# A change to a kernel

A Trainium2 kernel in raw Bass. Each change is traced through the code before it is run; then its result is given, and at the end why.

## The inputs

From the reference program:

~~~python
kernel_name = 'mk_flamingo_gated_d2_seqx_r4_18d514'
~~~

The reference program's inputs, by name, type and shape:

~~~text
x: float32 [16, 100, 256]
ctx_1024: float32 [16, 361, 256]
_lenS2: int32 [16]
mask_BxSxS2_bk1: bool [16, 100, 361]
g_xattn: float32 [2]
g_ffn: float32 [2]
L0_xattn_Wq: float32 [256, 256]
L0_xattn_bq: float32 [256]
L0_xattn_Wk: float32 [256, 256]
L0_xattn_bk: float32 [256]
L0_xattn_Wv: float32 [256, 256]
L0_xattn_bv: float32 [256]
L0_xattn_Wo: float32 [256, 256]
L0_xattn_bo: float32 [256]
L0_ffn_gate_w: float32 [256, 16]
L0_ffn_gate_b: float32 [16]
L0_ffn_ew1: float32 [16, 256, 512]
L0_ffn_ew3: float32 [16, 256, 512]
L0_ffn_ew2: float32 [16, 512, 256]
L0_ffn_sw1: float32 [2, 256, 512]
L0_ffn_sw3: float32 [2, 256, 512]
L0_ffn_sw2: float32 [2, 512, 256]
L1_xattn_Wq: float32 [256, 1024]
L1_xattn_Wk: float32 [256, 1024]
L1_xattn_Wv: float32 [256, 1024]
L1_xattn_Wo: float32 [1024, 256]
L1_xattn_q_norm_w: float32 [64]
L1_xattn_k_norm_w: float32 [64]
L1_ffn_router_w: float32 [8, 256]
L1_ffn_router_b: float32 [8]
L1_ffn_w1: float32 [8, 1024, 256]
L1_ffn_b1: float32 [8, 1024]
L1_ffn_w2: float32 [8, 256, 1024]
L1_ffn_b2: float32 [8, 256]
L1_ffn_ln_w: float32 [256]
L1_ffn_ln_b: float32 [256]
~~~

## The kernel

This version passes the check below. Parts that the changes do not touch are left out, as marked.

~~~python
from contextlib import ExitStack
import concourse.bass as bass
from concourse import mybir
ALU = mybir.AluOpType
ACT = mybir.ActivationFunctionType
AX = mybir.AxisListType
F32 = mybir.dt.float32
BF16 = mybir.dt.bfloat16
I32 = mybir.dt.int32
U8 = mybir.dt.uint8
P = 128
B, S, D = 16, 100, 256
N = B * S
KD = D // P
KEYS = 361
KEY_TILES = [(0, 128), (128, 128), (256, KEYS - 256)]
HEADS = 16
LN_EPS, RMS_EPS, LAST_EPS = 1e-5, 1e-5, 1e-12
CREDIT = 1
MASKED = 1e18
BIG = 1e30
E0, FF0, SHARED = 16, 512, 2
CAP0 = -(-N * 2 // E0 * 5 // 4)
# ... lines 24 to 26 left out
NBLK1 = (2 * N + E1 * (BLK1 - 1)) // BLK1
MAXB1 = -(-N // BLK1)
class Steps:
    def __init__(self, eng, sem, base=0):
        self.eng, self.sem, self.base, self.n = eng, sem, base, 0
    def then(self, ins):
        self.n += 1
        ins.then_inc(self.sem, 1)
        self.eng.wait_ge(self.sem, self.base + self.n)
# ... lines 36 to 39 left out
class Core:
    def __init__(self, nc, ctx, ins, out):
        self.nc, self.ins, self.out = nc, ins, out
        def sb(name, shape, dt=F32):
            return ctx.enter_context(nc.sbuf_tensor(name, shape, dt))
        self.x = sb("x_tokens", [S, B, D])
        self.xn = None
        self.xnT = sb("x_normed_T", [P, KD, N])
        self.ident = sb("identity", [P, P])
        self.ones = sb("ones", [P, P])
        self.tri = sb("tri_before", [P, P])
        self.gates = sb("gates", [P, 4])
        self.half = sb("minus_half", [P, 64])
# ... lines 53 to 59 stand in the diff
        self.sems, self.all_sems = [], []
    def __enter__(self):
        return self
    def __exit__(self, *a):
        self.nc.clear_and_free_semaphores(self.all_sems)
        self.nc.all_engine_barrier()
        return self.ctx.__exit__(*a)
    def sb(self, name, shape, dt=F32):
        return self.ctx.enter_context(self.nc.sbuf_tensor(f"{self.name}_{name}", shape, dt))
    def ps(self, name, shape=(P, 512), dt=F32):
        return self.ctx.enter_context(self.nc.psum_tensor(f"{self.name}_{name}", list(shape), dt))
    def sem(self, name):
        s = self.plain(name)
        self.sems.append(s)
        return s
# ... lines 75 to 78 left out
    def credit(self, sems=None):
        with self.nc.Block() as block:
            @block.sync
            def _(sync):
                for s in sems or self.sems:
                    sync.sem_inc(s, CREDIT)
def setup_phase(core):
    nc = core.nc
    with Phase(core, "setup") as ph:
        zeros = ph.sb("zeros", [P, D])
        g_raw = ph.sb("g_raw", [P, 4])
        loaded, cleared = ph.sem("loaded"), ph.sem("cleared")
        zeros_ready, blanks, shapes = ph.sem("zeros_ready"), ph.sem("blanks"), ph.sem("shapes")
        gates_ready = ph.sem("gates_ready")
        with nc.Block() as block:
            @block.sync
            def _(sync):
                sync.dma_start(core.x[:], core.ins["x"].rearrange("b s d -> s b d")).then_inc(loaded, 16)
                for j, g in enumerate(("g_xattn", "g_ffn")):
                    sync.dma_start(g_raw[:, 2 * j:2 * j + 2], core.ins[g].partition_broadcast(P)).then_inc(loaded, 16)
                sync.wait_ge(zeros_ready, 1)
                sync.dma_start(core.result0[E0 * CAP0:], zeros[:]).then_inc(cleared, 16)
                sync.wait_ge(cleared, 16)
                sync.wait_ge(loaded, 48)
            @block.gpsimd
            def _(pool):
                pool.memset(core.ident[:], 0.0).then_inc(blanks, 1)
                pool.memset(core.tri[:], 0.0).then_inc(blanks, 1)
                pool.memset(core.ones[:], 1.0).then_inc(blanks, 1)
                pool.memset(core.half[:], -0.5).then_inc(blanks, 1)
                pool.wait_ge(blanks, 4)
                pool.affine_select(out=core.ident[:], in_=core.ident[:], compare_op=ALU.not_equal, fill=1.0,
                                   base=0, pattern=[[-1, P]], channel_multiplier=1).then_inc(shapes, 1)
                pool.affine_select(out=core.tri[:], in_=core.tri[:], compare_op=ALU.is_ge, fill=1.0,
                                   base=0, pattern=[[-1, P]], channel_multiplier=1).then_inc(shapes, 1)
                pool.wait_ge(shapes, 2)
            @block.vector
            def _(dve):
                nc.vector.memset(zeros[:], 0.0).then_inc(zeros_ready, 1)
            @block.scalar
            def _(act):
                act.wait_ge(loaded, 48)
                nc.scalar.activation(core.gates[:], g_raw[:], ACT.Tanh).then_inc(gates_ready, 1)
                act.wait_ge(gates_ready, 1)
def norm_phase(core, name, router=None):
    nc = core.nc
    with Phase(core, name) as ph:
# ... lines 126 to 128 left out
        stage = ph.sb("stage", [S, 2, D])
        turned = ph.sb("turned", [P, 2, KD, S])
        psT = [ph.ps(f"psT{j}") for j in range(2)]
        psL = [ph.ps(f"psL{j}") for j in range(2)]
        stats_done, moments, rstd_ready = ph.sem("stats_done"), ph.sem("moments"), ph.sem("rstd_ready")
        normed, turned_ps, copied = ph.sem("normed"), ph.sem("turned_ps"), ph.sem("copied")
        scored, scores_copied, w_loaded = ph.sem("scored"), ph.sem("scores_copied"), ph.sem("w_loaded")
        pool_steps, kept = ph.sem("pool_steps"), ph.sem("kept")
# ... lines 137 to 141 left out
        ph.credit()
        with nc.Block() as block:
            if router:
                @block.sync
                def _(sync):
                    sync.dma_start(w_sb[:], w_dram.rearrange("(k p) e -> p k e", p=P)).then_inc(w_loaded, 16)
                    if b_dram is not None:
                        sync.dma_start(b_sb[:], b_dram.partition_broadcast(S)).then_inc(w_loaded, 16)
            @block.vector
            def _(dve):
                with dve.Fori(0, B) as i:
# ... lines 153 to 158 left out
                step.then(nc.vector.tensor_tensor(t0, me, mo, ALU.subtract))
# ... lines 160 to 163 left out
                with dve.Fori(0, B // 2) as j:
                    for q in range(2):
# ... lines 166 to 168 left out
                        nc.vector.tensor_scalar(stage[:, q, :], core.x[:, 2 * j + q, :], work[:, 0, bass.ds(2 * j + q, 1)],
                                                work[:, 1, bass.ds(2 * j + q, 1)], ALU.subtract, ALU.mult).then_inc(normed, 1)
# ... lines 171 to 179 left out
            def _(pool):
                step = Steps(pool, pool_steps, CREDIT)
                pool.wait_ge(moments, CREDIT + 6)
                step.then(pool.tensor_scalar(t1, t1, LN_EPS, None, ALU.add))
                pool.tensor_tensor(rstd, t1, core.half[0:S, 0:B], ALU.pow).then_inc(rstd_ready, 1)
            @block.tensor
            def _(pe):
                if router:
                    pe.wait_ge(w_loaded, CREDIT + (32 if b_dram is not None else 16))
                with pe.Fori(0, B // 2) as j:
                    for q in range(2):
                        pe.wait_ge(normed, CREDIT + 2 * j + q + 1)
                        pe.wait_ge(copied, CREDIT + 2 * j)
                        for k in range(KD):
                            last = nc.tensor.transpose(psT[q][:, k * S:(k + 1) * S], stage[:, q, k * P:(k + 1) * P],
                                                       core.ident[0:S, 0:S])
                        last.then_inc(turned_ps, 1)
                    if router:
                        for q in range(2):
                            pe.wait_ge(copied, CREDIT + 2 * j + q + 1)
                            pe.wait_ge(scores_copied, CREDIT + 2 * j)
                            for k in range(KD):
                                last = nc.tensor.matmul(psL[q][0:S, 0:E], turned[:, q, k, :], w_sb[:, k, :],
                                                        start=k == 0, stop=k == KD - 1)
                            last.then_inc(scored, 1)
            @block.scalar
            def _(act):
                with act.Fori(0, B // 2) as j:
                    for q in range(2):
                        if core.xn is not None:
                            act.wait_ge(normed, CREDIT + 2 * j + q + 1)
                            nc.scalar.copy(core.xn[:, 2 * j + q, :], stage[:, q, :]).then_inc(kept, 1)
                    for q in range(2):
                        act.wait_ge(turned_ps, CREDIT + 2 * j + q + 1)
                        if router:
                            act.wait_ge(scored, CREDIT + 2 * j)
                        src = psT[q][:, 0:KD * S].rearrange("p (k s) -> p k s", k=KD)
                        nc.scalar.copy(core.xnT[:, :, bass.ds((2 * j + q) * S, S)], src)
                        nc.scalar.copy(turned[:, q, :, :], src).then_inc(copied, 1)
# ... lines 219 to 234 left out
def attention_phase(core, layer):
    nc, ins = core.nc, core.ins
    pre = f"L{layer}_xattn_"
    DH = 16 if layer == 0 else 64
    W = HEADS * DH
    WC = W // P
    HALVES = max(1, W // 512)
    HW = min(W, 512)
# ... lines 243 to 257 left out
    with Phase(core, f"attn{layer}") as ph:
        R = mybir.dt.float32r
        wq = ph.sb("wq", [P, KD, W])
        wk, wv = ([ph.sb(f"{n}_{part}", [P, KD, W], R) for part in ("high", "low")] for n in ("wk", "wv"))
        wo = ph.sb("wo", [P, WC, D])
        ctx_raw = ph.sb("ctx_raw", [P, KD, KEYS])
        ctxT = [[ph.sb(f"ctxT{q}_{part}", [P, KD, EVEN], R) for part in ("high", "low")] for q in range(2)]
# ... lines 265 to 279 left out
        psP = [ph.ps(f"psP{j}") for j in range(2)]
# ... lines 281 to 287 left out
        (w_in, w_split, split_high, loaded, ctx_in, ctx_split, ctx_free, mask_in, piece_ready, piece_taken,
         off_ready, scored, masked_ready, probs_ready, probs_turned, probsT_ready, head_done,
         inv_ready, o_scaled, o_ready, y_ready, x_steps, cleared, const_steps, ints_ready,
         sync_passed, pool_passed, mask_passed, blank) = map(ph.sem, names)
        if layer == 0:
            stage = ph.sb("stage", [P, 4, W])
# ... lines 294 to 297 left out
            queries_ready, copies_ready = ph.sem("queries_ready"), ph.sem("copies_ready")
            consts, XS = 6, 2
        else:
            raw = ph.sb("raw", [P, 4, W])
            stage = raw
# ... lines 303 to 309 left out
            summed, rms_steps, scaled, xq_ready = map(ph.sem, ("summed", "rms_steps", "scaled", "xq_ready"))
# ... lines 311 to 320 left out
        with nc.Block() as block:
            @block.sync
            def _(sync):
                for n, name in enumerate(("Wk", "Wv")):
                    sync.dma_start(stage[:, 2 * n:2 * n + 2, :], ins[pre + name].rearrange("(k p) n -> p k n", p=P)).then_inc(w_in, 16)
# ... lines 326 to 341 left out
                with sync.Fori(1, B) as i:
                    sync.wait_ge(ctx_split, CREDIT + 2 * i)
                    sync.sem_inc(sync_passed, 1)
                    sync.dma_start(ctx_raw[:], ins["ctx_1024"][bass.ds(i, 1)].rearrange("b (k p) n -> p (b k) n", p=P)).then_inc(ctx_in, 16)
                    if layer == 0:
                        sync.wait_ge(off_ready, CREDIT + i)
                        sync.sem_inc(sync_passed, 1)
                        sync.dma_start(raw_mask[:], ins["mask_BxSxS2_bk1"][bass.ds(i, 1)].rearrange("b s n -> (b s) n")).then_inc(mask_in, 16)
            @block.tensor
            def _(pe):
                def piece(count, kind, b, q):
                    n, bank = count.next()
                    ps = psP[bank]
                    pe.wait_ge(piece_taken, count.one_before_last(n))
# ... lines 356 to 372 left out
                    elif kind[0] in "kv":
                        _, t, a = kind
                        k0, rows = KEY_TILES[t]
# ... lines 376 to 401 left out
                def step(b, q, following):
                    count = pieces_of(b, q)
# ... lines 404 to 416 left out
                    def values(h):
                        if h == 0:
                            pe.wait_ge(piece_taken, CREDIT + count.base + HALVES)
# ... lines 420 to 426 left out
                    pe.wait_ge(piece_taken, CREDIT + count.base - (HALVES + HALVES + 1 + HALVES if not isinstance(b, int) or b else 2 * HALVES))
# ... lines 428 to 448 left out
                    turned = count.base + count.n
# ... lines 450 to 456 left out
                count = Count()
# ... lines 458 to 461 left out
            def _(act):
                def take(count, kind, b, q):
                    n, bank = count.next()
                    ps = psP[bank]
                    act.wait_ge(piece_ready, CREDIT + n + 1)
                    copy = nc.scalar.copy
# ... lines 468 to 478 left out
                    elif kind[0] in "qk":
                        t = 0 if kind[0] == "q" else 1 + kind[1]
                        a = kind[2]
                        rows = S if t == 0 else KEY_TILES[t - 1][1]
# ... lines 483 to 487 left out
                    elif kind[0] == "v":
                        _, t, a = kind
                        rows = KEY_TILES[t][1]
                        last = copy(v[q][0:rows, t, a * HW:(a + 1) * HW], ps[0:rows, 0:HW])
                    elif kind[0] == "tq":
                        for r in range(2):
                            last = nc.scalar.activation(qT[q][:, 4 * kind[1]:4 * kind[1] + 4, r, :],
                                                        ps[:, 0:4 * S].rearrange("p (c s) -> p c s", c=4), ACT.Identity,
                                                        scale=pick[:, r:r + 1])
                    elif kind[0] == "tk":
                        last = copy(kT[q][:, kind[1], :], ps[:, 0:KEYS])
                    elif kind[0] == "o":
                        a, m = kind[1], min(4, WC)
                        last = copy(oT[:, 4 * a:4 * a + m, :], ps[:, 0:m * S].rearrange("p (c s) -> p c s", c=m))
                    else:
                        act.wait_ge(x_steps, CREDIT + XS * b)
                        nc.scalar.mul(y[:], ps[0:S, 0:D], core.gates[0:S, layer:layer + 1]).then_inc(y_ready, 1)
# ... lines 505 to 508 left out
                def stand_queries(b, count):
                    nc.scalar.copy(xq[:], core.xnT[:, :, bass.ds(b * S, S)]).then_inc(xq_ready, 1)
                def step(b, q, following):
                    count = pieces_of(b, q)
                    first = b * HEADS
                    def exp(h):
# ... lines 515 to 518 left out
                        nc.scalar.activation(probs[:, h % 2, :], masked[:, h % 2, :], ACT.Exp, bias=least[:, h:h + 1],
                                             scale=-1.0, accum_out=total[:, h:h + 1]).then_inc(probs_ready, 1)
                    exp(0)
                    for h in range(HEADS):
                        if h + 1 < HEADS:
                            exp(h + 1)
                        if h == 0:
                            for kind in V3:
                                take(count, kind, b, q)
                            if layer == 1 and following is not None:
                                stand_queries(following, count)
                        if following is not None:
                            for kind in QK.get(h, ()):
                                take(count, kind, following, 1 - q)
                    if following is not None:
                        for kind in V1:
                            take(count, kind, following, 1 - q)
                    for a in range(HALVES):
                        take(count, ("o", a), b, q)
                    if following is not None:
                        for kind in V2:
                            take(count, kind, following, 1 - q)
                    take(count, ("out",), b, q)
                for n, w in enumerate((wk, wv)):
                    act.wait_ge(w_in, CREDIT + 16 * (n + 1))
                    nc.scalar.copy(w[0][:], stage[:, 2 * n:2 * n + 2, :]).then_inc(split_high, 1)
# ... lines 545 to 548 left out
                count = Count()
                for kind in [k for h in sorted(QK) for k in QK[h]] + V1 + V2:
                    take(count, kind, 0, 0)
                steps(act, step)
            @block.gpsimd
            def _(pool):
                def split(b, q):
# ... lines 556 to 562 left out
                    pool.tensor_tensor(ctxT[q][1][:, :, 0:KEYS], ctx_raw[:], ctxT[q][0][:, :, 0:KEYS].bitcast(F32), ALU.subtract).then_inc(ctx_split, 1)
# ... lines 564 to 569 left out
                def norms(b, q):
                    if layer == 0:
                        return copy_queries(b, q)
                    count = Steps(pool, rms_steps, CREDIT + 8 * b)
                    for t in range(4):
                        rows = S if t == 0 else KEY_TILES[t - 1][1]
                        pool.wait_ge(summed, CREDIT + 8 * b + 2 * t + 2)
                        pool.sem_inc(pool_passed, 1)
                        count.then(pool.tensor_scalar(rms[0:rows, t, :], sums[0:rows, t, :], 1.0 / DH, RMS_EPS, ALU.mult, ALU.add))
                        count.then(pool.tensor_tensor(rms[0:rows, t, :], rms[0:rows, t, :], core.half[0:rows, 0:HEADS], ALU.pow))
                def add_output(b):
                    pool.wait_ge(y_ready, CREDIT + b + 1)
                    pool.sem_inc(pool_passed, 1)
                    row = core.x[:, bass.ds(b, 1), :].rearrange("p a d -> p (a d)")
                    count = Steps(pool, x_steps, CREDIT + XS * b)
                    if layer == 0:
                        count.then(pool.tensor_tensor(row, row, bo[:], ALU.add))
# ... lines 587 to 606 left out
                with pool.Fori(0, B // 2 - 1) as i:
# ... lines 608 to 615 left out
            def _(dve):
                gate = core.gates[0:S, layer:layer + 1]
                for n, w in enumerate((wk, wv)):
                    dve.wait_ge(split_high, CREDIT + n + 1)
                    nc.vector.tensor_tensor(w[1][:], stage[:, 2 * n:2 * n + 2, :], w[0][:].bitcast(F32), ALU.subtract).then_inc(w_split, 2)
# ... lines 621 to 634 left out
                def sum_squares(b, t, a):
                    rows = S if t == 0 else KEY_TILES[t - 1][1]
# ... lines 637 to 641 left out
                    nc.vector.tensor_reduce(sums[0:rows, t, a * 8:(a + 1) * 8],
                                            square[0:rows, a, :].rearrange("p (h d) -> p h d", d=DH),
                                            AX.X, ALU.add).then_inc(summed, 1)
                def scale(b, t):
                    rows = S if t == 0 else KEY_TILES[t - 1][1]
                    dve.wait_ge(rms_steps, CREDIT + 8 * b + 2 * (t + 1))
                    heads = raw[0:rows, t, :].rearrange("p (h d) -> p h d", d=DH)
                    nc.vector.tensor_tensor(heads, heads, bcast(rms[0:rows, t, :], DH), ALU.mult).then_inc(scaled, 1)
                def step(b, q, following):
# ... lines 651 to 654 left out
                    else:
                        length = lens[:, b:b + 1] if isinstance(b, int) else lens[:, bass.ds(b, 1)]
# ... lines 657 to 685 left out
                    for a in range(HALVES):
                        nh = HW // DH
                        ins_ = nc.vector.tensor_tensor(o[:, a * HW:(a + 1) * HW].rearrange("p (h d) -> p h d", d=DH),
                                                       psO[0:S, a, 0:HW].rearrange("p (h d) -> p h d", d=DH),
                                                       bcast(inv[:, a * nh:(a + 1) * nh], DH), ALU.mult)
                        if layer == 0:
                            ins_.then_inc(o_scaled, 1)
                            dve.wait_ge(o_scaled, CREDIT + b + 1)
                            nc.vector.tensor_tensor(o[:], o[:], bv[:], ALU.add).then_inc(o_ready, 1)
                        else:
                            ins_.then_inc(o_ready, 1)
# ... lines 697 to 703 left out
def slot_shape(layer):
    return (HALF0, 2 * E0) if layer == 0 else (P, NBLK1 * BLK1 // P)
def route_phase(core, layer, logits, weights, slots, place, blocks=None):
    nc, ins = core.nc, core.ins
    E = E0 if layer == 0 else E1
    with Phase(core, f"route{layer}") as ph:
        sc, hot1, hot2, work = (ph.sb(n, [S, B, E]) for n in ("sc", "hot1", "hot2", "work"))
        rev, rev_i = ph.sb("rev", [P, E]), ph.sb("rev_i", [P, E], I32)
        top = ph.sb("top", [S, 8, B])
        m1, m2, r1, r2, t0, t1, t2, t3 = (top[:, k, :] for k in range(8))
        steps, ints, exped, asked_exp, loaded = (ph.sem(n) for n in ("steps", "ints", "exped", "asked_exp", "loaded"))
        counted, to_count = ph.sem("counted"), ph.sem("to_count")
# ... lines 716 to 729 stand in the diff
            tot = ph.sb("tot", [P, 3, B, E1])
            cnt = ph.sb("cnt", [P, 6, E1])
            jrow_i, jrow = ph.sb("jrow_i", [P, NBLK1], I32), ph.sb("jrow", [P, NBLK1])
            cmp = ph.sb("cmp", [P, NBLK1, E1])
# ... lines 734 to 736 left out
        with ExitStack() as first:
            psA, psB = (first.enter_context(nc.psum_tensor(f"route{layer}_{n}", [P, 512], F32)) for n in ("psA", "psB"))
            with nc.Block() as block:
                @block.sync
# ... lines 741 to 756 stand in the diff
                    if layer == 0:
                        pool.iota(trash_i[:], [[0, 1]], base=E0 * CAP0, channel_multiplier=1).then_inc(ints, 1)
                        pool.memset(before[:], 0.0).then_inc(blank, 1)
                        pool.wait_ge(blank, 1)
                        pool.affine_select(out=before[:], in_=before[:], compare_op=ALU.is_ge, fill=-1e-38,
                                           base=-N, pattern=[[1, 2 * N]], channel_multiplier=-1).then_inc(before_ready, 1)
                    else:
                        pool.iota(jrow_i[:], [[1, NBLK1]], base=0, channel_multiplier=0).then_inc(ints, 1)
                        pool.iota(row_i[:], [[0, 1]], base=0, channel_multiplier=1).then_inc(ints, 1)
                @block.scalar
                def _(act):
                    act.wait_ge(asked_exp, 1)
# ... lines 769 to 779 stand in the diff
                def _(pe):
                    pe.wait_ge(to_count, 1)
# ... lines 782 to 789 stand in the diff
                        nc.tensor.matmul(psA[0:S, 0:B * E1], core.tri[0:S, 0:S], a, start=True, stop=True)
                        last = nc.tensor.matmul(psB[:, 0:B * E1], core.ones[0:S, :], a, start=True, stop=True)
                    last.then_inc(counted, 1)
                @block.vector
                def _(dve):
# ... lines 795 to 799 left out
                    if layer == 0:
                        step.then(v.tensor_copy(trash[:], trash_i[:]))
                        step.then(v.tensor_reduce(m1, logits, AX.X, ALU.max))
                        v.tensor_tensor(work[:], logits, bcast(m1, E), ALU.subtract).then_inc(asked_exp, 1)
# ... lines 804 to 820 left out
                    if layer == 0:
                        for k, hot in enumerate((hot1, hot2)):
                            step.then(v.tensor_tensor(work[:], hot[:], logits, ALU.mult))
                            step.then(v.tensor_reduce(weights[:, k, :], work[:], AX.X, ALU.add))
                        step.then(v.tensor_tensor(sc[:], hot1[:], hot2[:], ALU.add))
# ... lines 826 to 831 stand in the diff
                        step.then(v.tensor_scalar(t2, t1, 1.0, None, ALU.add))
                        step.then(v.reciprocal(weights[:, 0, :], t2))
                        step.then(v.tensor_tensor(weights[:, 1, :], t1, weights[:, 0, :], ALU.mult))
                        v.tensor_tensor(work[:], hot1[:], hot2[:], ALU.add).then_inc(to_count, 1)
                        dve.wait_ge(counted, 1)
                        each = psB[:, 0:B * E1].rearrange("p (t e) -> p t e", e=E1)
                        inside = psA[0:S, 0:B * E1].rearrange("p (t e) -> p t e", e=E1)
# ... lines 839 to 844 left out
                        count, nb, c0, c1, start, base = (cnt[:, k, :] for k in range(6))
                        step.then(v.tensor_copy(count, tot[:, a, B - 1]))
                        step.then(v.tensor_tensor(tot[:, 2], tot[:, a], each, ALU.subtract))
                        step.then(v.tensor_scalar(nb, count, 0.0, None, ALU.is_gt))
                        for j in range(1, MAXB1):
                            step.then(v.scalar_tensor_tensor(nb, count, float(BLK1 * j), nb, ALU.is_gt, ALU.add))
# ... lines 851 to 855 left out
                        step.then(v.tensor_tensor(start, c0, nb, ALU.subtract))
# ... lines 857 to 859 left out
                        for k, hot in enumerate((hot1, hot2)):
# ... lines 861 to 863 left out
                            for j, (op, by) in enumerate(((ALU.bitwise_and, P - 1), (ALU.logical_shift_right, 7))):
# ... lines 865 to 867 left out
                        step.then(v.tensor_reduce(be[:, 0, :], cmp[:], AX.X, ALU.add))
                        step.then(v.tensor_scalar(be[:, 0, :], be[:, 0, :], float(E1 - 1), None, ALU.min))
                        step.then(v.tensor_scalar(be[:, 1, :], be[:, 0, :], float(P), row[:, 0:1], ALU.mult, ALU.add))
                        step.then(v.tensor_copy(blocks[:, 0, :], be[:, 1, :]))
                        step.then(v.tensor_copy(blocks[:, 1, :], be[:, 0, :]))
# ... lines 873 to 893 stand in the diff
            def _(dve):
# ... lines 895 to 906 stand in the diff
                    step.then(v.scalar_tensor_tensor(place[:, 0, k, :], t1, -float(HALF0), rank[:, k, :], ALU.mult, ALU.add))
                    step.then(v.scalar_tensor_tensor(t2, r, -2.0, t1, ALU.mult, ALU.add))
                    step.then(v.tensor_scalar(t3, rank[:, k, :], float(CAP0), 2.0 * E0, ALU.is_ge, ALU.mult))
                    step.then(v.scalar_tensor_tensor(place[:, 1, k, :], t2, 2.0 * E0, t3, ALU.add, ALU.add))
                    step.then(v.tensor_scalar(t0, r, -float(CAP0), float(E0 * CAP0), ALU.mult, ALU.add))
                    step.then(v.tensor_tensor(t0, t0, rank[:, k, :], ALU.add))
                    step.then(v.tensor_scalar(t1, rank[:, k, :], float(CAP0), None, ALU.is_lt))
                    step.then(v.tensor_scalar(t0, t0, trash[0:S, :], None, ALU.subtract))
# ... lines 915 to 918 left out
def invert_phase(core, layer, place, tokens):
    nc = core.nc
    LO, HI = slot_shape(layer)
    with Phase(core, f"invert{layer}") as ph:
# ... lines 923 to 925 left out
        psI = ph.ps("psI")
        ints, steps, hot_ready, found, stored = (ph.sem(n) for n in ("ints", "steps", "hot_ready", "found", "stored"))
        with nc.Block() as block:
            @block.sync
            def _(sync):
                sync.dma_start(core.rows.rearrange("(b s) d -> s b d", s=S), core.xn[:]).then_inc(stored, 16)
                sync.wait_ge(stored, 16)
            @block.gpsimd
            def _(pool):
                pool.iota(lo_i[:], [[1, P]], base=0, channel_multiplier=0).then_inc(ints, 1)
                pool.iota(id_i[:], [[S, B]], base=0, channel_multiplier=1).then_inc(ints, 1)
            @block.vector
            def _(dve):
                v = nc.vector
                step = Steps(dve, steps)
                dve.wait_ge(ints, 2)
                step.then(v.tensor_copy(lo_row[:], lo_i[:]))
                step.then(v.tensor_copy(ids[:], id_i[:]))
                lo, hi = (place[:, j].rearrange("p k t -> p (k t)") for j in range(2))
                v.tensor_tensor(hot_lo[:], spread(lo_row[:, 0:LO], 2 * B), bcast(lo, LO), ALU.is_equal).then_inc(hot_ready, 1)
                step.then(v.tensor_tensor(hot_hi[:], spread(lo_row[:, 0:HI], 2 * B), bcast(hi, HI), ALU.is_equal))
                for k in range(2):
                    h = hot_hi[:, k * B:(k + 1) * B, :]
                    v.tensor_tensor(h, h, bcast(ids[:], HI), ALU.mult).then_inc(hot_ready, 1)
                dve.wait_ge(found, 1)
                step.then(v.tensor_copy(tokens[0:LO, 0:HI], psI[0:LO, 0:HI]))
            @block.tensor
            def _(pe):
                pe.wait_ge(hot_ready, 3)
                for j in range(2 * B):
                    last = nc.tensor.matmul(psI[0:LO, 0:HI], hot_lo[:, j, :], hot_hi[:, j, :], start=j == 0, stop=j == 2 * B - 1)
                last.then_inc(found, 1)
def shared_phase(core, acc):
# ... lines 959 to 961 left out
    with Phase(core, "shared") as ph:
# ... lines 963 to 966 left out
        ps1, ps3, psY = ([ph.ps(f"{n}{j}") for j in range(2)] for n in ("ps1", "ps3", "psY"))
        loaded, both, silu, hidden, y_ready, y_taken = (ph.sem(n) for n in ("loaded", "both", "silu", "hidden", "y_ready", "y_taken"))
        ph.credit()
        with nc.Block() as block:
            @block.sync
            def _(sync):
                for s in range(SHARED):
                    sync.dma_start(w1[:, s], ins["L0_ffn_sw1"][s].rearrange("(k p) f -> p k f", p=P)).then_inc(loaded, 16)
                    sync.dma_start(w3[:, s], ins["L0_ffn_sw3"][s].rearrange("(k p) f -> p k f", p=P)).then_inc(loaded, 16)
                    sync.dma_start(w2[:, s], ins["L0_ffn_sw2"][s].rearrange("(k p) f -> p k f", p=P)).then_inc(loaded, 16)
            @block.tensor
            def _(pe):
                pe.wait_ge(loaded, CREDIT + 16 * 3 * SHARED)
                with pe.Fori(0, B // Q) as i:
                    for j in range(NH):
                        s, f = divmod(j, FC)
                        pe.wait_ge(hidden, CREDIT + i * NH + max(j - 1, 0))
                        for w, ps in ((w1, ps1), (w3, ps3)):
                            for k in range(KD):
                                last = nc.tensor.matmul(ps[j % 2][:, 0:Q * S], w[:, s, k, f * P:(f + 1) * P],
                                                        core.xnT[:, k, bass.ds(i * Q * S, Q * S)], start=k == 0, stop=k == KD - 1)
# ... lines 988 to 997 left out
            def _(act):
                with act.Fori(0, B // Q) as i:
                    for j in range(NH):
                        act.wait_ge(both, CREDIT + i * NH + j + 1)
                        act.wait_ge(hidden, CREDIT + i * NH + max(j - 1, 0))
                        nc.scalar.activation(act1[:, j % 2, :], ps1[j % 2][:, 0:Q * S], ACT.Silu).then_inc(silu, 1)
            @block.vector
            def _(dve):
                with dve.Fori(0, B // Q) as i:
                    dve.wait_ge(y_ready, CREDIT + i * Q)
                    for j in range(NH):
                        dve.wait_ge(silu, CREDIT + i * NH + j + 1)
                        nc.vector.tensor_tensor(hid[:, j, :], ps3[j % 2][:, 0:Q * S], act1[:, j % 2, :], ALU.mult).then_inc(hidden, 1)
                    for q in range(Q):
                        dve.wait_ge(y_ready, CREDIT + i * Q + q + 1)
                        nc.vector.tensor_scalar(acc[:, bass.ds(i * Q + q, 1), :].rearrange("p a d -> p (a d)"), psY[q % 2][0:S, 0:D],
                                                1.0 / SHARED, None, ALU.mult).then_inc(y_taken, 1)
def experts_phase(core, layer, tokens, blocks=None):
# ... lines 1016 to 1018 left out
    NX = E0 if layer == 0 else NBLK1
# ... lines 1020 to 1022 left out
    with Phase(core, f"experts{layer}") as ph:
# ... lines 1024 to 1030 left out
        ps1, ps3 = ([ph.ps(f"{n}{j}") for j in range(2)] for n in ("ps1", "ps3"))
        psX, psY = ([ph.ps(f"{n}{j}") for j in range(2)] for n in ("psX", "psY"))
        w_in, x_in = ([ph.plain(f"{n}{q}") for q in range(2)] for n in ("w_in", "x_in"))
        y_out, done = ([ph.sem(f"{n}{q}") for q in range(2)] for n in ("y_out", "done"))
        turned, xsT_ready, both, silu, hidden, y_ready, y_taken = (ph.sem(n) for n in (
            "turned", "xsT_ready", "both", "silu", "hidden", "y_ready", "y_taken"))
        passed, pool_passed, act_passed = ph.sem("passed"), ph.sem("pool_passed"), ph.sem("act_passed")
# ... lines 1038 to 1044 left out
        which_ready = ph.sem("which_ready")
        NW = 3 if layer == 0 else 4
        ph.credit()
        with nc.Block() as block:
            if layer == 0:
                @block.sync
                def _(sync):
                    with sync.Fori(0, NX // 2) as i:
                        for q in range(2):
                            sync.wait_ge(done[q], CREDIT + i)
                            sync.sem_inc(passed, 1)
                            for w, name in ((w1[q], "ew1"), (w3[q], "ew3"), (w2[q], "ew2")):
                                sync.dma_start(w[:], ins[f"L0_ffn_{name}"][bass.ds(2 * i + q, 1)].rearrange(
                                    "e (k p) f -> p (e k) f", p=P)).then_inc(w_in[q], 16)
            @block.gpsimd
            def _(pool):
                with pool.Fori(0, NX // 2) as i:
                    for q in range(2):
                        pool.wait_ge(done[q], CREDIT + i)
                        pool.sem_inc(pool_passed, 1)
                        for h in range(2):
                            pool.tensor_copy(which[0:HALF, q, h, :], tokens[0:HALF, bass.ds(4 * i + 2 * q + h, 1)]).then_inc(which_ready, 1)
                        if layer == 1:
                            for k in range(2):
                                pool.tensor_copy(which[:, q, 2 + k, :], blocks[:, k, bass.ds(2 * i + q, 1)]).then_inc(which_ready, 1)
                        pool.wait_ge(which_ready, CREDIT + (2 * i + q + 1) * NWHICH)
                        pool.sem_inc(pool_passed, 1)
                        for h in range(2):
                            pool.indirect_dma_start(xs[q][:, h, :], None, core.rows, bass.IndirectOffsetOnAxis(
                                ap=which[0:HALF, q, h, :], axis=0)).then_inc(x_in[q], 16)
                        if layer == 1:
                            for dst, src, k in ((w1[q][:].rearrange("p k f -> p (k f)"), ins["L1_ffn_w1"], 0),
# ... lines 1077 to 1079 left out
                                pool.indirect_dma_start(dst, None, src, bass.IndirectOffsetOnAxis(
                                    ap=which[:, q, 2 + k, :], axis=0)).then_inc(w_in[q], 16)
            @block.tensor
            def _(pe):
                with pe.Fori(0, NX // 2) as i:
                    for q in range(2):
# ... lines 1086 to 1092 left out
                        last.then_inc(turned, 1)
                        pe.wait_ge(w_in[q], 16 * NW * (i + 1))
                        pe.wait_ge(xsT_ready, CREDIT + n + 1)
                        for f in range(FC):
                            pe.wait_ge(hidden, CREDIT + n * FC + max(f - 1, 0))
                            for w, ps in ((w1, ps1), (w3, ps3)) if layer == 0 else ((w1, ps1),):
                                for k in range(KD):
                                    last = nc.tensor.matmul(ps[f % 2][:, 0:SL], w[q][:, k, f * P:(f + 1) * P],
# ... lines 1101 to 1110 left out
            def _(act):
                with act.Fori(0, NX // 2) as i:
                    for q in range(2):
                        n = 2 * i + q
                        act.wait_ge(turned, CREDIT + n + 1)
                        nc.scalar.copy(xsT[q][:], psX[q][:, 0:KD * SL].rearrange("p (k s) -> p k s", k=KD)).then_inc(xsT_ready, 1)
# ... lines 1117 to 1127 left out
                        act.dma_start(result[bass.ds(n * SL, SL), :].rearrange("(h p) d -> p h d", p=HALF), ys[q][:]).then_inc(y_out[q], 16)
# ... lines 1129 to 1131 left out
            def _(dve):
                with dve.Fori(0, NX // 2) as i:
                    for q in range(2):
                        n = 2 * i + q
                        if layer == 0:
                            dve.wait_ge(y_ready, CREDIT + n)
                            for f in range(FC):
                                dve.wait_ge(silu, CREDIT + n * FC + f + 1)
                                nc.vector.tensor_tensor(hid[q][:, f, :], ps3[f % 2][:, 0:SL], act1[:, f % 2, :], ALU.mult).then_inc(hidden, 1)
                        dve.wait_ge(y_out[q], CREDIT + 16 * i)
                        dve.wait_ge(y_ready, CREDIT + n + 1)
                        src = psY[q][0:HALF, 0:2 * D].rearrange("p (h d) -> p h d", h=2)
                        if layer == 0:
                            nc.vector.tensor_copy(ys[q][:], src).then_inc(y_taken, 1)
                        else:
                            nc.vector.tensor_tensor(ys[q][:], src, spread(b2[q][0:HALF, :], 2), ALU.add).then_inc(y_taken, 1)
                        dve.wait_ge(y_taken, CREDIT + n + 1)
                        dve.sem_inc(done[q], 1)
def combine_phase(core, layer, slots, weights, acc):
    nc, ins = core.nc, core.ins
    result = core.result0 if layer == 0 else core.result1
    with Phase(core, f"combine{layer}") as ph:
        ys = ph.sb("ys", [S, 2, B, D])
        sums = ph.sb("sums", [S, B, D])
        fetched, summed, loaded, stored = ph.plain("fetched"), ph.sem("summed"), ph.sem("loaded"), ph.sem("stored")
        stats_done, moments, rstd_ready, pool_steps, normed = (ph.sem(n) for n in ("stats_done", "moments", "rstd_ready", "pool_steps", "normed"))
# ... lines 1158 to 1164 left out
        with nc.Block() as block:
            @block.gpsimd
            def _(pool):
                for t in range(B):
                    for k in range(2):
                        pool.indirect_dma_start(ys[:, k, t, :], None, result,
                                                bass.IndirectOffsetOnAxis(ap=slots[:, k, t:t + 1], axis=0)).then_inc(fetched, 16)
                if layer == 1:
                    step = Steps(pool, pool_steps, CREDIT)
                    pool.wait_ge(moments, CREDIT + 6)
                    step.then(pool.tensor_scalar(t1, t1, LAST_EPS, None, ALU.add))
                    pool.tensor_tensor(rstd, t1, core.half[0:S, 0:B], ALU.pow).then_inc(rstd_ready, 1)
            @block.vector
            def _(dve):
# ... lines 1179 to 1182 left out
                with dve.Fori(0, B) as t:
                    PER = 3
                    for k in range(2):
                        v.scalar_tensor_tensor(tile(sums, t), ys[:, k, bass.ds(t, 1), :].rearrange("p a d -> p (a d)"),
                                               weights[:, k, bass.ds(t, 1)], tile(acc if k == 0 else sums, t), ALU.mult, ALU.add).then_inc(summed, 1)
# ... lines 1188 to 1211 left out
            def _(sync):
                if layer == 1:
                    sync.dma_start(ln_w[:], ins["L1_ffn_ln_w"].partition_broadcast(S)).then_inc(loaded, 16)
                    sync.dma_start(ln_b[:], ins["L1_ffn_ln_b"].partition_broadcast(S)).then_inc(loaded, 16)
                    for h in range(2):
                        sync.wait_ge(normed, CREDIT + 4 * B * (h + 1) // 2)
                        sync.dma_start(core.out[8 * h:8 * h + 8].rearrange("b s d -> s b d"), core.x[:, 8 * h:8 * h + 8, :]).then_inc(stored, 16)
                    sync.wait_ge(stored, CREDIT + 32)
def program(nc, ins, out):
    with ExitStack() as ctx:
        core = Core(nc, ctx, ins, out)
# ... lines 1223 to 1241 left out
        core.xn = None
# ... lines 1243 to 1275 left out
~~~

## The check

Each version is built for the chip and then run in the instruction-level simulator with its race detector on. The run must end, and the outputs must be finite and agree with the reference within bounds. A version can fail by a data race, a semaphore race, a deadlock, NaN or inf, wrong values, a read of memory that it has not written, or a refusal by the build. The simulator fills memory that was never written with NaN and refuses most reads of bytes that still belong to an earlier tile. The race detector takes semaphore waits and drains, with what follows from them, as order. Queue order serves between TensorE's matmuls and transposes, except in the row-tile case below; on another engine it does not order a compute instruction's write after an earlier compute instruction's read, whatever the distance. It also counts as data races, when nothing orders them, two engines on one PSUM bank and 32-partition quadrant, reads included; two matmuls from different row tiles of one tiling mode into one bank and quadrant; and two Pool instructions in which different Q7 cores both read or both write the same 16 partitions, the cores being counted from each operand's start partition. A wait on an engine's compute instruction covers its earlier compute instructions. Most reads of SBUF or PSUM bytes last written under another tensor's name are refused, padding included.

## Change 1, to the kernel above

~~~diff
--- before.py
+++ after.py
@@ -53,7 +53,7 @@
         self.rows = nc.dram_tensor("rows_dram", [N, D], F32, kind="Internal").ap()
         self.result0 = nc.dram_tensor("results0_dram", [E0 * CAP0 + P, D], F32, kind="Internal").ap()
         self.result1 = nc.dram_tensor("results1_dram", [NBLK1 * BLK1, D], F32, kind="Internal").ap()
-        self.bounce = nc.dram_tensor("turn_dram", [3, 2, P, S], F32, kind="Internal").ap()
+        self.bounce = nc.dram_tensor("turn_dram", [5, 2, P, S], BF16, kind="Internal").ap()
 class Phase:
     def __init__(self, core, name):
         self.core, self.nc, self.name, self.ctx = core, core.nc, name, ExitStack()
@@ -716,14 +716,16 @@
         gate_b = ph.sb("gate_b", [S, E])
         if layer == 0:
             trash_i, trash = ph.sb("trash_i", [P, 1], I32), ph.sb("trash", [P, 1])
-            turned = ph.sb("turned", [P, 3, 2, S])
-            wT = ph.sb("wT", [E0, N])
-            hotT = ph.sb("hotT", [E0, 2, N])
-            stage = ph.sb("stage", [E0, 2, S])
+            turned = ph.sb("turned", [P, 5, 2, S], BF16)
+            rest = ph.sb("rest", [P, 2, S])
+            wT = ph.sb("wT", [3 * E0, N], BF16)
+            hotT = ph.sb("hotT", [3 * E0, 2, N], BF16)
             before = ph.sb("before", [S, 2 * N])
             above = ph.sb("above", [S, 2, 4, 400], BF16)
             rank = ph.sb("rank", [S, 2, B])
-            staged, selected, ranked, before_ready = (ph.sem(n) for n in ("staged", "selected", "ranked", "before_ready"))
+            parts_ready = ph.sem("parts_ready")
+            selected, before_ready = ph.sem("selected"), ph.sem("before_ready")
+            ranked = [ph.sem(f"ranked{k}") for k in range(2)]
             out_turned, bounced, back, blank = (ph.sem(n) for n in ("out_turned", "bounced", "back", "blank"))
         else:
             part_i = ph.sb("part_i", [S, B], I32)
@@ -741,16 +743,18 @@
                 def _(sync):
                     if layer == 0:
                         sync.dma_start(gate_b[:], ins["L0_ffn_gate_b"].partition_broadcast(S)).then_inc(loaded, 16)
-                        sync.wait_ge(out_turned, 2)
-                        for q in range(3):
-                            for h in range(2):
-                                sync.dma_start(core.bounce[q, h], turned[:, q, h, :]).then_inc(bounced, 16)
-                        sync.wait_ge(bounced, 96)
+                        for what, ready, count in (((3, 4), out_turned, 2), ((0, 1, 2), parts_ready, 1)):
+                            sync.wait_ge(ready, count)
+                            for q in what:
+                                sync.dma_start(core.bounce[q].rearrange("h p m -> p h m"), turned[:, q]).then_inc(bounced, 16)
+                        sync.wait_ge(bounced, 16 * 5)
                         back_view = core.bounce.rearrange("q h (t e) m -> q e (h t) m", e=E0)
-                        sync.dma_start(wT[:].rearrange("e (t m) -> e t m", m=S), back_view[0]).then_inc(back, 16)
-                        for k in range(2):
-                            sync.dma_start(hotT[:, k, :].rearrange("e (t m) -> e t m", m=S), back_view[1 + k]).then_inc(back, 16)
-                        sync.wait_ge(back, 48)
+                        for part in range(3):
+                            rows = slice(part * E0, (part + 1) * E0)
+                            sync.dma_start(wT[rows].rearrange("e (t m) -> e t m", m=S), back_view[part]).then_inc(back, 16)
+                            for k in range(2):
+                                sync.dma_start(hotT[rows, k, :].rearrange("e (t m) -> e t m", m=S), back_view[3 + k]).then_inc(back, 16)
+                        sync.wait_ge(back, 16 * 9)
                 @block.gpsimd
                 def _(pool):
                     pool.iota(rev_i[:], [[-1, E]], base=E, channel_multiplier=0).then_inc(ints, 1)
@@ -769,11 +773,8 @@
                     if layer == 0:
                         nc.scalar.activation(sc[:], work[:], ACT.Exp).then_inc(exped, 1)
                         act.wait_ge(counted, 1)
-                        for q in range(3):
-                            ps = (psA, psB)[q // 2]
-                            ins_ = nc.scalar.copy(turned[:, q, :, :], ps[:, (q % 2) * 2 * S:(q % 2 + 1) * 2 * S].rearrange("p (h s) -> p h s", h=2))
-                            if q:
-                                ins_.then_inc(out_turned, 1)
+                        for k, ps in enumerate((psB[:, 0:2 * S], psB[:, 2 * S:4 * S])):
+                            nc.scalar.copy(turned[:, 3 + k], ps.rearrange("p (h s) -> p h s", h=2)).then_inc(out_turned, 1)
                     else:
                         nc.scalar.activation(t1, t0, ACT.Exp).then_inc(exped, 1)
                 @block.tensor
@@ -782,8 +783,8 @@
                     if layer == 0:
                         for q, src in enumerate((work, hot1, hot2)):
                             for h in range(2):
-                                a = ((q % 2) * 2 + h) * S
-                                last = nc.tensor.transpose((psA, psB)[q // 2][:, a:a + S],
+                                ps, a = (psA, h * S) if q == 0 else (psB, ((q - 1) * 2 + h) * S)
+                                last = nc.tensor.transpose(ps[:, a:a + S],
                                                            src[:, 8 * h:8 * h + 8, :].rearrange("p t e -> p (t e)"), core.ident[0:S, 0:S])
                     else:
                         a = work[:].rearrange("p t e -> p (t e)")
@@ -826,6 +827,11 @@
                         step.then(v.tensor_tensor(work[:], sc[:], logits, ALU.mult))
                         step.then(v.tensor_scalar(sc[:], sc[:], -1.0, BIG, ALU.add, ALU.mult))
                         v.tensor_tensor(work[:], work[:], sc[:], ALU.add).then_inc(to_count, 1)
+                        dve.wait_ge(counted, 1)
+                        step.then(v.tensor_copy(turned[:, 0], psA[:, 0:2 * S].rearrange("p (h s) -> p h s", h=2)))
+                        step.then(v.tensor_tensor(rest[:], psA[:, 0:2 * S].rearrange("p (h s) -> p h s", h=2), turned[:, 0], ALU.subtract))
+                        step.then(v.tensor_copy(turned[:, 1], rest[:]))
+                        v.tensor_tensor(turned[:, 2], rest[:], turned[:, 1], ALU.subtract).then_inc(parts_ready, 1)
                     else:
                         v.tensor_tensor(t0, m2, m1, ALU.subtract).then_inc(asked_exp, 1)
                         dve.wait_ge(exped, 1)
@@ -873,21 +879,15 @@
         if layer == 1:
             return
         psW = [ph.ps(f"psW{k}", [P, 4, 512]) for k in range(2)]
-        ph.credit((staged, selected, ranked))
+        ph.credit((selected, *ranked))
         with nc.Block() as block:
-            @block.scalar
-            def _(act):
-                with act.Fori(0, B) as t:
-                    act.wait_ge(selected, CREDIT + 2 * t)
-                    nc.scalar.copy(stage[:], hotT[:, :, bass.ds(t * S, S)]).then_inc(staged, 1)
             @block.tensor
             def _(pe):
                 with pe.Fori(0, B) as t:
-                    pe.wait_ge(staged, CREDIT + t + 1)
                     for k in range(2):
-                        pe.wait_ge(ranked, CREDIT + 2 * t)
+                        pe.wait_ge(ranked[k], CREDIT + t)
                         for a in range(4):
-                            last = nc.tensor.matmul(psW[k][0:S, a, 0:400], stage[:, k, :], wT[:, 400 * a:400 * a + 400],
+                            last = nc.tensor.matmul(psW[k][0:S, a, 0:400], hotT[:, k, bass.ds(t * S, S)], wT[:, 400 * a:400 * a + 400],
                                                     start=True, stop=True)
                         last.then_inc(selected, 1)
             @block.vector
@@ -895,12 +895,12 @@
                 v = nc.vector
                 with dve.Fori(0, B) as t:
                     for k in range(2):
-                        dve.wait_ge(ranked, CREDIT + 2 * t)
                         dve.wait_ge(selected, CREDIT + 2 * t + k + 1)
                         v.scalar_tensor_tensor(above[:, k], psW[k][0:S, :, 0:400], weights[:, k, bass.ds(t, 1)],
                                                before[:, bass.ds(N - t * S, N)].rearrange("p (a m) -> p a m", a=4),
-                                               ALU.subtract, ALU.is_gt, accum_out=rank[:, k, bass.ds(t, 1)]).then_inc(ranked, 1)
-                dve.wait_ge(ranked, CREDIT + 2 * B)
+                                               ALU.subtract, ALU.is_gt, accum_out=rank[:, k, bass.ds(t, 1)]).then_inc(ranked[k], 1)
+                for k in range(2):
+                    dve.wait_ge(ranked[k], CREDIT + B)
                 step = Steps(dve, steps, carried[0].n)
                 for k, r in enumerate((r1, r2)):
                     step.then(v.tensor_scalar(t1, rank[:, k, :], float(HALF0), None, ALU.is_ge))
~~~

### Trace

1. Hunks in order.
   - `bounce` becomes [5,2,P,S] BF16.
   - `turned` is [P,5,2,S] BF16. `rest` is new. `wT` and `hotT` grow to 48 partitions in BF16. `stage` and `staged` go. `parts_ready` is new, and `ranked` becomes two semaphores.
   - The sync queue stores five planes and loads nine pieces.
   - ACT copies only `psB`, to planes 3 and 4.
   - PE keeps `work` in `psA` and both hot masks in `psB`.
   - DVE gains a wait on `counted` and a three-part split.
   - The second block loses its ACT body. PE takes its stationary operand from `hotT` at a loop offset. DVE drops its first wait.

2. Could the PE placement overlap? q=0 gives `psA` columns 0 and 100. q=1 gives `psB` 0 and 100, and q=2 gives `psB` 200 and 300. The last column is 399, inside one 512-column bank. ACT reads `psB[:, 0:2*S]` and `psB[:, 2*S:4*S]`, which are hot1 and hot2. DVE reads `psA[:, 0:2*S]`, which is work. These are separate banks, so ACT and DVE reading at the same time do not meet. Both wait on `counted` for 1, which the last transpose raises and which covers the earlier ones.

3. Can the new DVE wait close a cycle? DVE issues `work` with `.then_inc(to_count, 1)` and then waits on `counted`. PE needs only `to_count` before raising `counted`. ACT's `exped` comes before its own `counted` wait, and DVE has consumed it by then. No engine waits on `parts_ready` except sync. There is no cycle.

4. Split on DVE:
   - The first copy writes `turned[:, 0]` and goes through `step.then`, so it is complete before `rest` reads it.
   - `rest` has one PSUM input and one BF16 SBUF input, which suits the limit of one PSUM tensor input per VectorE instruction.
   - `turned[:, 1]` is waited on before the last subtract.
   - The last subtract raises `parts_ready`, and all three planes are finished at that point.
   - The extra step counts enter `steps`. The second block starts from `carried[0].n`. The line that fills `carried` is left out, and `n` is read after the block is traced.

5. Store loop: the first trip waits `out_turned` for 2, which only ACT's two copies raise, and stores planes 3 and 4. The second waits `parts_ready` for 1 and stores 0, 1 and 2. Five DMAs of 16 make 80, equal to `16 * 5`. The wait is on the full total, so mixed early completions cannot satisfy it. Meanwhile DVE may still write planes 0 to 2 while the DMAs read 3 and 4; the bytes are disjoint.
   The DRAM view `h p m -> p h m` has shape [128,2,100], as `turned[:, q]` has.

6. Loads: in `q h (t e) m -> q e (h t) m` the t step is 16*100 = 1600 elements, and eight of them make 12800, the h step, so (h t) merges to 16. For part 0 the rows are 0:16, for part 1 16:32, for part 2 32:48. Each gets `back_view[part]` and both masks from planes 3 and 4. Nine DMAs give 144, equal to `16 * 9`. All 48 partitions and 1600 columns of `wT` and `hotT` are written before the first block ends. Source and destination dtypes are both BF16, so no cast falls on the HWDGE queue.

7. Are values kept? The rank compares a selected weight with `weights` down to zero, with `before` at 0 or -1e-38, so a one-ulp loss would break ties against itself.
   A float32 value is a multiple of its ulp, 2^(e-23). After rounding to eight bits, the remainder is at most 2^15 ulps. After the second rounding it is at most 2^6 ulps, which eight bits hold exactly. So the three planes sum to the original. Values near -1e30, for unselected experts, stay finite in BF16.
   In the matmul each column has one expert set, repeated in three row groups. The nonzero products are high, middle and low, and 0 times a finite -1e30 adds nothing. High plus middle, then plus low, is exact in the fp32 accumulator. A pairing of high with low first could round, only where high was rounded up to a power of two; that is rare.
   The masks are 0 and 1, exact in BF16. A weight so small that its low part vanished would be far below typical logits.

8. Matmul legality: the stationary operand is `hotT[:, k, bass.ds(t*S,S)]`, [48,100]. The moving one is [48,400], and the output [100,400] of fp32 sits in bank a of `psW[k]`. All start at partition 0, with both operands BF16. Every matmul uses the same row tile, so queue order serves.
   One open point is the stationary address held in a register. The printed kernel used a copied `stage` here, and elsewhere copies `xq` and `turned`. The Trainium skill's TensorE page makes the weight load a separate instruction, with its own access pattern; nothing there forbids a moving start. The Trainium skill does not say how the builder treats it. This remains a residual doubt, not a failure.

9. Second block, t=0: `ranked[0]` and `ranked[1]` hold 1 from `ph.credit((selected, *ranked))`. PE passes CREDIT+0 and writes `psW[0]`, so `selected` reaches 2; then k=1 brings it to 3. DVE waits for 1+0+0+1 = 2, then 3. For t=1, PE needs `ranked[0]` at 2, meaning DVE finished reading `psW[0]`. DVE may still read `psW[1]`, which is four other banks. At t=8, k=1: PE needs `ranked[1]` at 9, and DVE needs `selected` at 19. At t=15, k=1: 16 and 33, the full total. Both semaphores have one producer engine each after the credit.

10. The removed DVE wait guarded rewriting `above[:, k]`. Does anything still order it? DVE at (t,k) waits for `selected` = 1+2t+k+1. PE raises that only after `ranked[k]` reached CREDIT+t, which is DVE's own completion at (t-1,k). The chain DVE, PE, DVE orders the write after the write. `above[:, 0]` and `above[:, 1]` are disjoint, and `rank` columns differ per t and k.

11. The ACT body is gone, with its waits on `selected`. PE's wait on `staged` went too, and no printed line of `route_phase` still names `stage` or `staged`. After the loop, both `ranked[k]` reach CREDIT+16 = 17 before `rank` is read. That covers every accumulator write.

12. Space: `wT` falls from 6400 to 3200 bytes per partition and `hotT` from 12800 to 6400. `turned` goes from 2400 to 2000. `rest` adds the 800 that `stage` gave back. `psW` still takes all eight banks after `psA` and `psB` are released.

13. Weighing: no certain fault was found. The riskiest new access is DVE's rewrite of `above[:, k]` with its own wait removed, closed by `pe.wait_ge(ranked[k], CREDIT + t)` ahead of the `selected` increment. The remaining doubt is the builder's handling of the moving stationary operand, with a smaller one about exactness. The forecast is a pass.

Verdict before the run: it passes the check (chance of passing: 80 in 100).

### Result

The version passed the check.

## Why change 1 passed

A near version failed with a data race:

~~~text
PsumBankConflict: PSUM bank conflict (core 0): Activation READ(route0_psA) and the earlier DVE READ(route0_psA) both use PSUM bank 0, partitions 0-31, and nothing orders them: the earlier instruction is DVE instruction #960 and engine Activation is only synchronized with DVE instructions through #959.
Prior Instruction I-3103 : DVE TensorCopy wait:S[route0_counted]>=1 out=[dt.bfloat16@route0_turned_set:[[1000, 128], [1, 200]]] in=[dt.float32@route0_psA_set:[[512, 128], [1, 200]]]  update:S[route0_steps]++1
[cut]
~~~

From that version to this one (the hunks that bear on the fault; 6 others are left out):

~~~diff
--- before.py
+++ after.py
@@ -772,5 +774,5 @@
                         nc.scalar.activation(sc[:], work[:], ACT.Exp).then_inc(exped, 1)
                         act.wait_ge(counted, 1)
-                        for k, ps in enumerate((psA[:, 2 * S:4 * S], psB[:, 0:2 * S])):
+                        for k, ps in enumerate((psB[:, 0:2 * S], psB[:, 2 * S:4 * S])):
                             nc.scalar.copy(turned[:, 3 + k], ps.rearrange("p (h s) -> p h s", h=2)).then_inc(out_turned, 1)
                     else:
@@ -782,6 +784,6 @@
                         for q, src in enumerate((work, hot1, hot2)):
                             for h in range(2):
-                                a = ((q % 2) * 2 + h) * S
-                                last = nc.tensor.transpose((psA, psB)[q // 2][:, a:a + S],
+                                ps, a = (psA, h * S) if q == 0 else (psB, ((q - 1) * 2 + h) * S)
+                                last = nc.tensor.transpose(ps[:, a:a + S],
                                                            src[:, 8 * h:8 * h + 8, :].rearrange("p t e -> p (t e)"), core.ident[0:S, 0:S])
                     else:
~~~

The place most easily broken is the moment after `counted` reaches 1. ACT and DVE both wait for it, and nothing orders their next PSUM reads against each other.

The near version left hot1's transposes beside work's. ACT's first copy read `psA[:, 2 * S:4 * S]` while DVE copied `psA[:, 0:2 * S]` into `turned[:, 0]`. The message names that DVE TensorCopy, with `out` 200 columns of `turned`, and an Activation read of `route0_psA` in bank 0. The columns are disjoint, but the bank and the partitions are the same. ACT was ordered with DVE only through #959, and the copy is #960.

This version places work alone with `(psA, h * S) if q == 0 else (psB, ((q - 1) * 2 + h) * S)`, and ACT reads only `psB[:, 0:2 * S]` and `psB[:, 2 * S:4 * S]`. DVE reads only `psA`, so no order is needed. In the kernel before the change ACT alone evacuated these transposes.

The rule comes from the message and from the Trainium skill's PSUM page: two engines on one bank and quadrant collide, two reads included, whichever columns they touch. That page measured ScalarE reads against VectorE reads raising the error on trn2. Neither version was run on a chip.

The trace in hindsight. The forecast was right. Step 2 decided it: work in `psA` for DVE, both masks in `psB` for ACT, last column 399. Recounted and right are the DMA totals 80 and 144, the `selected` waits 2, 3, 19 and 33, and the byte sizes in step 12. Step 4 rested on the left-out line that fills `carried`. The pass settles step 8's doubt about the loop-offset stationary operand for the build and simulator only. Step 7's rare rounding case stays open; the pass shows only that it did no harm on these inputs.

To carry over. When a PSUM evacuation done by one engine is split between two that wait on the same signal, check that each reads its own bank; disjoint columns of one bank and quadrant still collide, even when both only read.
